# A change to a kernel

A Trainium2 kernel in raw Bass. Each change is traced through the code before it is run; then its result is given, and at the end why.

## The reference

~~~python
import numpy as np
import jax
import jax.numpy as jnp
def _softmax(x, axis=-1):
    return jax.nn.softmax(x, axis=axis)
def _gelu(x):
    return jax.nn.gelu(x, approximate=True)
def _silu(x):
    return jax.nn.silu(x)
def _sigmoid(x):
    return jax.nn.sigmoid(x)
def _layernorm(x, axis=-1, eps=1e-05):
    m = jnp.mean(x, axis=axis, keepdims=True)
    v = jnp.var(x, axis=axis, keepdims=True)
    return (x - m) / jnp.sqrt(v + eps)
def _scatter_add(tgt, idx, src, axis=0):
    return tgt.at[idx].add(src)
def _segment_sum(src, seg, n):
    return jax.ops.segment_sum(src, seg, n)
kernel_name = 'mk_adaln_d1_jaxref_r8_06bfbe'
def setup_inputs(seed: int=0):
    np.random.seed(seed)
    _w = jnp.asarray
    def _L0_attn_setup():
        import jax, jax.numpy as jnp
        import numpy as np
        B, S, HID = (2, 256, 128)
        NH, NKV, D = (16, 4, 64)
        SCALE = 1.0 / np.sqrt(D).astype(np.float32)
        SOFTCAP = 30.0
        WINDOW = 128
        NEG = -1e+30
        key = jax.random.key(seed)
        kx, kq, kk, kv, ko = jax.random.split(key, 5)
        std = 0.02
        return {'x': jax.random.normal(kx, (B, S, HID), jnp.float32), 'Wq': jax.random.normal(kq, (NH * D, HID), jnp.float32) * std, 'Wk': jax.random.normal(kk, (NKV * D, HID), jnp.float32) * std, 'Wv': jax.random.normal(kv, (NKV * D, HID), jnp.float32) * std, 'Wo': jax.random.normal(ko, (HID, NH * D), jnp.float32) * std}
    _L0_attn_in = _L0_attn_setup()
    def _L0_ffn_setup():
        import jax, jax.numpy as jnp
        import numpy as np
        def _moe_forward(x, Wg, W1, b1, W2, b2):
            B, S, H = x.shape
            E = Wg.shape[1]
            tokens = x.reshape(-1, H)
            T = tokens.shape[0]
            C = -(-T // E)
            logits = tokens @ Wg
            gates = jax.nn.softmax(logits, axis=-1)
            idx = jnp.argmax(gates, axis=1)
            mask1 = jax.nn.one_hot(idx, E, dtype=gates.dtype)
            locations1 = jnp.cumsum(mask1, axis=0) - 1.0
            mask1 = mask1 * (locations1 < C).astype(gates.dtype)
            loc_s = jnp.sum(locations1 * mask1, axis=1).astype(jnp.int32)
            gates1 = jnp.sum(gates * mask1, axis=1)
            loc_oh = jax.nn.one_hot(loc_s, C, dtype=gates.dtype)
            dispatch = mask1[:, :, None] * loc_oh[:, None, :]
            combine = gates1[:, None, None] * dispatch
            expert_in = jnp.einsum('tec,th->ech', dispatch, tokens)
            hidden = jax.nn.relu(jnp.einsum('ech,ehf->ecf', expert_in, W1) + b1[:, None, :])
            expert_out = jnp.einsum('ecf,efh->ech', hidden, W2) + b2[:, None, :]
            out = jnp.einsum('tec,ech->th', combine, expert_out)
            return out.reshape(B, S, H)
        key = jax.random.key(seed)
        ks = jax.random.split(key, 6)
        B, S, H, F, E = (4, 256, 128, 512, 8)
        x = jax.random.normal(ks[0], (B, S, H), dtype=jnp.float32)
        Wg = jax.random.normal(ks[1], (H, E), dtype=jnp.float32) * (1.0 / np.sqrt(H))
        W1 = jax.random.normal(ks[2], (E, H, F), dtype=jnp.float32) * (1.0 / np.sqrt(H))
        b1 = jnp.zeros((E, F), dtype=jnp.float32)
        W2 = jax.random.normal(ks[3], (E, F, H), dtype=jnp.float32) * (1.0 / np.sqrt(F))
        b2 = jnp.zeros((E, H), dtype=jnp.float32)
        return {'x': x, 'Wg': Wg, 'W1': W1, 'b1': b1, 'W2': W2, 'b2': b2}
    _L0_ffn_in = _L0_ffn_setup()
    _L0_c = _w((lambda *s: np.random.randn(*s).astype(np.float32) * 0.05)(4, 128))
    _L0_wmod = _w((lambda *s: np.random.randn(*s).astype(np.float32) * 0.05)(128, 6 * 128) * 128 ** (-0.5))
    _d = {'L0_attn_x': _L0_attn_in['x'], 'L0_attn_Wq': _L0_attn_in['Wq'], 'L0_attn_Wk': _L0_attn_in['Wk'], 'L0_attn_Wv': _L0_attn_in['Wv'], 'L0_attn_Wo': _L0_attn_in['Wo'], 'L0_ffn_Wg': _L0_ffn_in['Wg'], 'L0_ffn_W1': _L0_ffn_in['W1'], 'L0_ffn_b1': _L0_ffn_in['b1'], 'L0_ffn_W2': _L0_ffn_in['W2'], 'L0_ffn_b2': _L0_ffn_in['b2'], 'L0_c': _L0_c, 'L0_wmod': _L0_wmod}
    _x0 = _d['L0_attn_x']
    _d['L0_attn_x'] = jax.random.normal(jax.random.fold_in(jax.random.key(seed), 1), (4, 1024, 128), dtype=_x0.dtype)
    del _x0
    return _d
def reference(L0_attn_x, L0_attn_Wq, L0_attn_Wk, L0_attn_Wv, L0_attn_Wo, L0_ffn_Wg, L0_ffn_W1, L0_ffn_b1, L0_ffn_W2, L0_ffn_b2, L0_c, L0_wmod):
    def _L0_attn_ref(x, Wq, Wk, Wv, Wo):
        import jax, jax.numpy as jnp
        import numpy as np
        B, S, HID = (2, 256, 128)
        NH, NKV, D = (16, 4, 64)
        SCALE = 1.0 / np.sqrt(D).astype(np.float32)
        SOFTCAP = 30.0
        WINDOW = 128
        NEG = -1e+30
        b, s, _ = x.shape
        n_rep = NH // NKV
        q = (x @ Wq.T).reshape(b, s, NH, D)
        k = (x @ Wk.T).reshape(b, s, NKV, D)
        v = (x @ Wv.T).reshape(b, s, NKV, D)
        k = jnp.repeat(k, n_rep, axis=2)
        v = jnp.repeat(v, n_rep, axis=2)
        scores = jnp.einsum('bqhd,bkhd->bhqk', q, k) * SCALE
        scores = SOFTCAP * jnp.tanh(scores / SOFTCAP)
        i = jnp.arange(s)[:, None]
        j = jnp.arange(s)[None, :]
        mask = (j <= i) & (j > i - WINDOW)
        scores = jnp.where(mask, scores, NEG)
        p = jax.nn.softmax(scores, axis=-1)
        o = jnp.einsum('bhqk,bkhd->bqhd', p, v).reshape(b, s, NH * D)
        return o @ Wo.T
    def _L0_ffn_ref(x, Wg, W1, b1, W2, b2):
        import jax, jax.numpy as jnp
        import numpy as np
        def _moe_forward(x, Wg, W1, b1, W2, b2):
            B, S, H = x.shape
            E = Wg.shape[1]
            tokens = x.reshape(-1, H)
            T = tokens.shape[0]
            C = -(-T // E)
            logits = tokens @ Wg
            gates = jax.nn.softmax(logits, axis=-1)
            idx = jnp.argmax(gates, axis=1)
            mask1 = jax.nn.one_hot(idx, E, dtype=gates.dtype)
            locations1 = jnp.cumsum(mask1, axis=0) - 1.0
            mask1 = mask1 * (locations1 < C).astype(gates.dtype)
            loc_s = jnp.sum(locations1 * mask1, axis=1).astype(jnp.int32)
            gates1 = jnp.sum(gates * mask1, axis=1)
            loc_oh = jax.nn.one_hot(loc_s, C, dtype=gates.dtype)
            dispatch = mask1[:, :, None] * loc_oh[:, None, :]
            combine = gates1[:, None, None] * dispatch
            expert_in = jnp.einsum('tec,th->ech', dispatch, tokens)
            hidden = jax.nn.relu(jnp.einsum('ech,ehf->ecf', expert_in, W1) + b1[:, None, :])
            expert_out = jnp.einsum('ecf,efh->ech', hidden, W2) + b2[:, None, :]
            out = jnp.einsum('tec,ech->th', combine, expert_out)
            return out.reshape(B, S, H)
        return _moe_forward(x, Wg, W1, b1, W2, b2)
    x = L0_attn_x
    mod = (_silu(L0_c) @ L0_wmod).reshape(L0_c.shape[0], 6, 1, -1)
    sa, ca, ga, sb, cb, gb = (mod[:, 0], mod[:, 1], mod[:, 2], mod[:, 3], mod[:, 4], mod[:, 5])
    ga = (2 * (ga >= 0) - 1) * jnp.maximum(jnp.abs(ga), 0.25)
    gb = (2 * (gb >= 0) - 1) * jnp.maximum(jnp.abs(gb), 0.25)
    h = _layernorm(x, axis=-1) * (1 + ca) + sa
    x = x + ga * _L0_attn_ref(h, L0_attn_Wq, L0_attn_Wk, L0_attn_Wv, L0_attn_Wo)
    h = _layernorm(x, axis=-1) * (1 + cb) + sb
    x = x + gb * _L0_ffn_ref(h, L0_ffn_Wg, L0_ffn_W1, L0_ffn_b1, L0_ffn_W2, L0_ffn_b2)
    return x
_drawn_inputs = setup_inputs
def setup_inputs(seed=0):
    import zlib
    import numpy as np
    out = dict(_drawn_inputs(seed))
    spreads = {'L0_ffn_b1': (0.0, 0.8), 'L0_ffn_b2': (0.0, 0.8)}
    factors = {'L0_attn_Wq': 8.0, 'L0_attn_Wk': 8.0, 'L0_attn_Wv': 8.0, 'L0_attn_Wo': 8.0}
    for name, (base, spread) in spreads.items():
        noise = np.random.default_rng([zlib.crc32(name.encode()), seed]).standard_normal(out[name].shape)
        drawn = base * np.exp(spread * noise) if base else spread * noise
        out[name] = jnp.asarray(drawn.astype(out[name].dtype))
    for name, factor in factors.items():
        out[name] = (out[name] * factor).astype(out[name].dtype)
    return out
~~~

## The kernel

This version passes the check below. Parts that the changes do not touch are left out, as marked.

~~~python
from contextlib import ExitStack
import numpy as np
import concourse.bass as bass
from concourse import mybir
F32 = mybir.dt.float32
F32R = mybir.dt.float32r
BF16 = mybir.dt.bfloat16
I32 = mybir.dt.int32
U32 = mybir.dt.uint32
ALU = mybir.AluOpType
ACT = mybir.ActivationFunctionType
P = 128
BATCHES = 4
SEQ = 1024
HEADS, KV, D = 16, 4, 64
# ... lines 16 to 19 left out
EXPERTS, FF = 8, 512
FC = FF // P
TOKENS = BATCHES * SEQ
TILES = TOKENS // P
BATCH_TILES = SEQ // P
BLOCKS = TILES // 2
BT = 2 * P
CAP = TOKENS // EXPERTS
ST = CAP // P
# ... lines 29 to 42 stand in the diff
    ("k",): 4,
    ("logits", 0): 4, ("logits", 1): 2,
    ("pv", 0): 4, ("pv", 1): 4,
    ("q", 0): 4, ("q", 1): 5, ("q", 2): 5, ("q", 3): 3,
    ("sums", 0): 5, ("sums", 1): 0,
    ("v",): 1,
    ("wo",): 1,
# ... lines 50 to 53 left out
def is_tile(t):
    return 0 <= t < TILES
def in_turn(t):
    return 0 <= t < TILES - 2
def first(t):
    return t % BATCH_TILES == 0
def later_tiles(t):
    return t - (t + BATCH_TILES - 1) // BATCH_TILES
def mixes(t):
    return t // BATCH_TILES + 1 if t % VM_RING == 0 else t // VM_RING + 1
def merges(t, h):
    return 2 * later_tiles(t) + h + 1
def build(nc, x, wq, wk, wv, wo, wg, w1, b1, w2, b2, c, wmod, out):
    sorted_rows = nc.dram_tensor("sorted_rows", [EXPERTS * TOKENS, ROW], F32, kind="Internal").ap()
    mod_dram = nc.dram_tensor("mod_dram", [BATCHES, 3 * P], F32, kind="Internal").ap()
    ctx = ExitStack()
    with ctx:
        def sb(name, shape, dt=F32):
            return ctx.enter_context(nc.sbuf_tensor(name, shape, dt))
        def pb(name, shape):
            return ctx.enter_context(nc.psum_tensor(name, shape, F32))
        def sem(name):
            return ctx.enter_context(nc.semaphore(name))
        def sems(*names):
            return [sem(n) for n in names]
        x_sb = sb("x_sb", [P, TILES, P])
# ... lines 80 to 94 left out
        rows_at = sb("rows_at", [P, 2 * ST * ROW])
        xT = sb("xT", [P, 2, 2, CAP], F32R)
        WqH, WqL = sb("WqH", [P, HEADS * D], F32R), sb("WqL", [P, HEADS * D], F32R)
        WkH, WkL = sb("WkH", [P, KV * D], F32R), sb("WkL", [P, KV * D], F32R)
        WvH, WvL = sb("WvH", [P, KV * D], F32R), sb("WvL", [P, KV * D], F32R)
# ... lines 100 to 102 left out
        cT = sb("cT", [P, BATCHES])
# ... lines 104 to 120 left out
        PAY = sb("PAY", [P, PAY_RING, ROW])
# ... lines 122 to 130 left out
        zeros = sb("zeros", [P, P])
        ident = sb("ident", [P, P])
        before = sb("before", [P, P])
        earlier = YT[:, 0:P]
        earlier_b = sb("earlier_b", [P, P], BF16)
        ones_b = sb("ones_b", [P, P], BF16)
        ones32 = sb("ones32", [P, 32])
# ... lines 138 to 144 stand in the diff
            for i in range(wide.shape[1] // (ST * ROW)):
                rows.append(wide[:, i * ST * ROW:(i + 1) * ST * ROW].rearrange("p (s r) -> p s r", r=ROW))
        w2_at = [O[:, n // 2, n % 2, :] for n in range(4)] + [K[:, n, :, :].rearrange("p a b -> p (a b)") for n in range(2)] + [
            VD[:, 2 * n:2 * n + 2, :].rearrange("p a b -> p (a b)") for n in range(2)]
        w2_sb = [at.rearrange("p (c n) -> p c n", n=P) for at in w2_at]
        w1_sb = w_stage[:, :].rearrange("p (e f) -> p e f", e=EXPERTS)
        hidden = [PM[:, 2 * n:2 * n + 2, :].rearrange("p a (b s) -> p (a b) s", s=CAP) for n in range(2)]
        xTH, xTL = xT[:, 0, :, :], xT[:, 1, :, :]
        w1H, w1L = (w[:, :].rearrange("p (n f) -> p n f", n=2) for w in (WqH, WqL))
        b2_row = V[:, 0:4, :].rearrange("p a (b n) -> p (a b) n", n=P)
# ... lines 155 to 163 stand in the diff
        rows_in = [sem(f"rows_in{n}") for n in range(EXPERTS)]
        w2_in = [sem(f"w2_in{n}") for n in range(EXPERTS)]
        mixed_in = [sem(f"mixed_in{n}") for n in range(VM_RING)]
        final_out = [sem(f"final_out{n}") for n in range(2)]
        consts, banks_cleared, c_exped, c_plus, c_inverted, silu_done, columns_done, rows_done, mod_kept, sa_kept, ca_kept = sems(
            "consts", "banks_cleared", "c_exped", "c_plus", "c_inverted", "silu_done", "columns_done", "rows_done", "mod_kept", "sa_kept", "ca_kept")
        cb_kept, sign_done, size_done, gate_half, gates_kept, weights_h, weights_l = sems(
            "cb_kept", "sign_done", "size_done", "gate_half", "gates_kept", "weights_h", "weights_l")
        ga_signed, ga_kept, ga_sized, ga_half, ga_done = sems("ga_signed", "ga_kept", "ga_sized", "ga_half", "ga_done")
        stats1_done, mv1_done, var1_done, rstd1_done, minus1_done, shift1_done, normed1, x_turned, xh_done, xf_done, xl_done = sems(
            "stats1_done", "mv1_done", "var1_done", "rstd1_done", "minus1_done", "shift1_done", "normed1", "x_turned", "xh_done", "xf_done", "xl_done")
        k_projected, k_kept, v_projected, v_kept, vd_done = sems("k_projected", "k_kept", "v_projected", "v_kept", "vd_done")
        q_projected = [sem(f"q_projected{g}") for g in range(KV)]
        q_kept = [sem(f"q_kept{n}") for n in range(KV)]
        scored, merged, tanhed, exped, masked, pv_done, summed = sems(
            "scored", "merged", "tanhed", "exped", "masked", "pv_done", "summed")
        sums_turned, inverted, spread_done, scaled, oh_done, ol_done = sems(
            "sums_turned", "inverted", "spread_done", "scaled", "oh_done", "ol_done")
        wo_done, yT_kept, y_turned, x1_done, stats2_done, mv2_done, var2_done, rstd2_done = sems(
            "wo_done", "yT_kept", "y_turned", "x1_done", "stats2_done", "mv2_done", "var2_done", "rstd2_done")
        n_done, m_done, h2_done, h2_turned, h2_kept, logits_done, l_kept, top_done, at_done, neg_done = sems(
            "n_done", "m_done", "h2_done", "h2_turned", "h2_kept", "logits_done", "l_kept", "top_done", "at_done", "neg_done")
        one_done, seen_done, e_done, gate_done, g_done, placed, slot_done, slot_i_done, id_done = sems(
            "one_done", "seen_done", "e_done", "gate_done", "g_done", "placed", "slot_done", "slot_i_done", "id_done")
        rows_turned, xTH_kept, xTL_kept, w1H_kept, w1L_kept, up_done, relu_done, down_done, b2_added, g_scaled, x_added = sems(
            "rows_turned", "xTH_kept", "xTL_kept", "w1H_kept", "w1L_kept", "up_done", "relu_done", "down_done", "b2_added",
            "g_scaled", "x_added")
        more_scaled, more_done = sems("more_scaled", "more_done")
        stage_q = w_stage[:, 0:HEADS * D]
        stage_k = w_stage[:, HEADS * D:(HEADS + KV) * D]
        stage_v = w_stage[:, (HEADS + KV) * D:(HEADS + 2 * KV) * D]
        stage_m = w_stage[:, (HEADS + 2 * KV) * D:(HEADS + 2 * KV) * D + 6 * P]
# ... lines 196 to 207 stand in the diff
        last_banks = [turns[:, n, :] for n in (4, 5, 0, 1)]
        bank = {}
# ... lines 210 to 239 stand in the diff
                sp.wait_ge(v_kept, t // 2 + 1)
                if t >= VM_RING:
                    sp.wait_ge(pv_done, t - VM_RING + 1)
                for half, tile in enumerate((t, t - 1)):
                    sp.dma_start(VM[HALVES[half], t % VM_RING, :], V[HALVES[half], tile % V_RING, :]).then_inc(mixed_in[t % VM_RING], 16)
            def store_x(t):
                r = t % PAY_RING
                sp.wait_ge(x1_done, t + 1)
                sp.dma_start(out[t * P:(t + 1) * P, :], PAY[:, r, ROW_X:ROW_X + P]).then_inc(x1_out[r], 16)
            for e in range(-24, TILES - 14, 2):
                if is_tile(e + 23):
                    mix_v(e + 23)
                if is_tile(e + 14):
                    store_x(e + 14)
                if is_tile(e + 15):
# ... lines 255 to 260 stand in the diff
            sp.wait_ge(scored, 2 * TILES)
            for r in range(PAY_RING):
                sp.wait_ge(pay_out[r], 16 * (TILES // PAY_RING))
            for e in range(EXPERTS):
                if e == 0:
                    sp.dma_start(rows[e][:, :, 0:P], sorted_v[e][:, :, 0:P]).then_inc(rows_in[e], 16)
                    sp.dma_start(rows[e][:, :, P:ROW], sorted_v[e][:, :, P:ROW]).then_inc(row_rest_in, 16)
                    sp.wait_ge(oh_done, 2 * TILES)
                    sp.wait_ge(ol_done, 2 * TILES)
                    sp.wait_ge(summed, TILES)
                else:
                    sp.dma_start(rows[e], sorted_v[e]).then_inc(rows_in[e], 16)
                sp.dma_start(w2_sb[e], w2[e].rearrange("(c p) n -> p c n", p=P)).then_inc(w2_in[e], 16)
            for n in range(2):
                sp.wait_ge(final_out[n], 16 * ST * EXPERTS // 2)
        def program_pe(pe):
            freed = [None] * 6
            def take(*use):
# ... lines 279 to 284 left out
                bank[use] = turns[:, n, :]
                return n, bank[use]
            def take_two(*use):
# ... lines 288 to 291 left out
                bank[use] = turns[:, n:n + 2, :]
                return n, bank[use]
# ... lines 294 to 304 left out
            def project_k(k):
                n, ps = take("k", k)
                if k == 0:
                    pe.wait_ge(weights_l, SPLIT_K + 1)
                pe.wait_ge(xl_done, k + 1)
                for c_ in range(2):
                    w = slice(c_ * P, (c_ + 1) * P)
                    last = three_passes(ps[:, c_ * BT:(c_ + 1) * BT], WkH[:, w], WkL[:, w], XH[:, k % 2, :], XL[:, k % 2, :])
                last.then_inc(k_projected, 1)
                freed[n] = k_kept, k + 1
            def project_v(k):
                n, ps = take("v", k)
                if k == 0:
                    pe.wait_ge(weights_l, SPLIT_V + 1)
                pe.wait_ge(xl_done, k + 1)
                for j in range(2):
                    tok, dst = slice(j * P, (j + 1) * P), ps[:, j * BT:(j + 1) * BT]
                    pe.matmul(dst, XH[:, k % 2, tok], WvH[:, :], start=True, stop=False)
                    pe.matmul(dst, XL[:, k % 2, tok], WvH[:, :], start=False, stop=False)
                    last = pe.matmul(dst, XH[:, k % 2, tok], WvL[:, :], start=False, stop=True)
                last.then_inc(v_projected, 1)
                freed[n] = v_kept, k + 1
            def project_q(k, g):
                n, ps = take("q", k, g)
                if k == 0:
                    pe.wait_ge(weights_l, SPLIT_Q0 + 1 if g < 2 else SPLIT_Q1 + 1)
                pe.wait_ge(xl_done, k + 1)
                for a in range(2):
                    w = slice((2 * g + a) * P, (2 * g + a + 1) * P)
                    last = three_passes(ps[:, a * BT:(a + 1) * BT], WqH[:, w], WqL[:, w], XH[:, k % 2, :], XL[:, k % 2, :])
# ... lines 335 to 368 left out
            def attend(t):
# ... lines 370 to 372 left out
                def probabilities(p, rows, g, c):
                    return p[rows, (2 * t + g // 2) % P_RING, g % 2 * REP * P:(g % 2 + 1) * REP * P].rearrange(
# ... lines 375 to 411 left out
            def out_project(k):
                n, ps = take("wo", k)
                if k == 0:
                    pe.wait_ge(weights_l, SPLIT_O0 + 1)
# ... lines 416 to 431 left out
            def turn_h2(t):
                n, ps = take("h2", t)
                pe.wait_ge(h2_done, t + 1)
                pe.transpose(ps[:, 0:P], PAY[:, t % PAY_RING, ROW_H:ROW_H + P], ident[:, :]).then_inc(h2_turned, 1)
# ... lines 436 to 449 left out
            n, ps = take("columns")
            pe.wait_ge(banks_cleared, 1)
            pe.wait_ge(silu_done, 1)
            pe.wait_ge(wmod_in, 16)
            for j in range(3):
                last = pe.matmul(ps[:, 4 * j:4 * j + BATCHES], stage_m[:, j * P:(j + 1) * P], siluT[:, :], start=True, stop=True)
# ... lines 456 to 461 stand in the diff
            for e in range(-20, TILES - 8, 2):
                if in_turn(e + 10):
                    turn_h2(e + 10)
                if is_tile(e + 16):
                    project_q(e // 2 + 8, 1)
                    project_q(e // 2 + 8, 0)
# ... lines 468 to 515 left out
            n, ps = take("warm")
# ... lines 517 to 521 left out
            def turn_rows(e):
# ... lines 523 to 525 left out
                for s in range(ST):
                    last = pe.transpose(turn_banks[e % 2][:, s * P:(s + 1) * P], rows[e][:, s, ROW_H:ROW_H + P], ident[:, :])
# ... lines 528 to 548 left out
            def down_last():
# ... lines 550 to 552 left out
                for s in range(ST):
# ... lines 554 to 569 left out
        def program_act(act):
            def split_high(i):
                act.wait_ge(split_in[i], 16)
                act.activation(split[i][0], split[i][2], ACT.Copy).then_inc(weights_h, 1)
            def normalise1(t):
                k, j = divmod(t, 2)
                act.wait_ge(shift1_done, k + 1)
                if k:
                    act.wait_ge(x_turned, k)
                act.activation(XN[:, j * P:(j + 1) * P], x_sb[:, t, :], ACT.Identity, bias=shift1[:, t:t + 1],
                               scale=rstd1[:, t:t + 1]).then_inc(normed1, 1)
            def high_x(k):
                b = 2 * k // BATCH_TILES
                act.wait_ge(x_turned, k + 1)
                if k == 0:
                    act.wait_ge(ca_kept, 1)
                if k >= 2:
                    act.wait_ge(v_projected, k - 1)
                    act.wait_ge(k_projected, k - 1)
                    for g in range(KV):
                        act.wait_ge(q_projected[g], k - 1)
                act.activation(XH[:, k % 2, :], bank["x", k][:, 0:BT], ACT.Identity, bias=sa_col[:, b:b + 1],
                               scale=ca_col[:, b:b + 1]).then_inc(xh_done, 1)
            def keep_k(k):
# ... lines 594 to 596 left out
                act.activation(K[:, k % K_RING, :, :], bank["k", k].rearrange("p (c n) -> p c n", c=2), ACT.Copy).then_inc(k_kept, 1)
            def keep_v(k):
# ... lines 599 to 602 left out
                act.activation(V[:, r:r + 2, :], bank["v", k].rearrange("p (t n) -> p t n", t=2), ACT.Copy).then_inc(v_kept, 1)
            def keep_q(k, n):
# ... lines 605 to 607 left out
                act.activation(Q[:, k % Q_RING, 2 * n:2 * n + 2, :], bank["q", k, n].rearrange("p (c n) -> p c n", c=2),
# ... lines 609 to 631 left out
            def keep_y(k):
# ... lines 633 to 635 left out
                else:
                    act.wait_ge(consts, CONSTS)
                    act.wait_ge(ga_done, 1)
                b = 2 * k // BATCH_TILES
                act.activation(YT[:, :], bank["wo", k][:, 0:BT], ACT.Copy, scale=ga_col[:, b:b + 1]).then_inc(yT_kept, 1)
            def keep_h2(t):
                act.wait_ge(h2_turned, t + 1)
                if t:
                    act.wait_ge(logits_done, t)
                act.activation(h2T[:, :], bank["h2", t][:, 0:P], ACT.Copy).then_inc(h2_kept, 1)
            def gate_row(t):
# ... lines 647 to 653 stand in the diff
                               scale=gate[:, t:t + 1]).then_inc(g_done, 1)
            def exp_gate(t):
                act.wait_ge(neg_done, t + 1)
                if t:
# ... lines 658 to 669 stand in the diff
                if is_tile(e + 10):
                    expose(e + 10, 1)
                if is_tile(e + 9):
# ... lines 673 to 679 stand in the diff
                if is_tile(e + 11):
                    weigh(e + 11, 0)
                if is_tile(e + 12):
                    keep_q(e // 2 + 6, 0)
                if is_tile(e + 11):
                    expose(e + 11, 0)
                if is_tile(e + 12):
# ... lines 687 to 692 left out
                    gate_row(e + 5)
                if e == -12:
                    split_high(SPLIT_O1)
                    split_high(SPLIT_O0)
                if is_tile(e + 12):
                    keep_v(e // 2 + 6)
                if in_turn(e + 6):
# ... lines 700 to 708 stand in the diff
                if is_tile(e + 8):
                    keep_y(e // 2 + 4)
                if in_turn(e + 7):
                    keep_h2(e + 7)
                if in_turn(e + 6):
                    gate_row(e + 6)
# ... lines 715 to 732 left out
            def split_w1(e):
                if e >= 2:
                    act.wait_ge(up_done, FC * (e - 1))
                act.activation(w1H[:, e % 2, :], w1_sb[:, e, :], ACT.Copy).then_inc(w1H_kept, 1)
            def high_rows(e):
                act.wait_ge(rows_turned, e + 1)
                if e >= 2:
                    act.wait_ge(up_done, FC * (e - 1))
                act.activation(xTH[:, e % 2, :], turn_banks[e % 2], ACT.Copy).then_inc(xTH_kept, 1)
            def relu(e):
                if e >= 2:
                    act.wait_ge(down_done, 2 * (e - 1))
# ... lines 745 to 751 stand in the diff
            split_w1(1)
            high_rows(0)
            relu(0)
            high_rows(1)
            for e in range(1, EXPERTS - 1):
                relu(e)
                split_w1(e + 1)
                high_rows(e + 1)
            relu(EXPERTS - 1)
        def program_dve(dve):
            def split_low(i):
# ... lines 763 to 769 stand in the diff
            def gather1(t):
                dve.wait_ge(stats1_done, t + 1)
                dve.bn_aggr(mv1[:, t, :], stats1[:, t % 2, :]).then_inc(mv1_done, 1)
            def full_x(k):
                b = 2 * k // BATCH_TILES
                x_ps = bank["x", k][:, 0:BT]
                dve.wait_ge(xh_done, k + 1)
                dve.tensor_scalar(x_ps, x_ps, ca_col[:, b:b + 1], sa_col[:, b:b + 1], ALU.mult, ALU.add).then_inc(xf_done, 1)
            def low_x(k):
                dve.wait_ge(xf_done, k + 1)
                dve.tensor_tensor(XL[:, k % 2, :], bank["x", k][:, 0:BT], XH[:, k % 2, :].bitcast(F32), ALU.subtract).then_inc(xl_done, 1)
            def merge(t, h):
# ... lines 782 to 784 left out
                dve.copy_predicated(own[:, :, :].rearrange("p a (r n) -> p (a r) n", n=P),
                                    before[:, :].bitcast(U32).unsqueeze(1).to_broadcast([P, 2 * REP, P]),
                                    bank["before", t, h].rearrange("p a (r n) -> p (a r) n", n=P)).then_inc(merged, 1)
            def turn_sums(t):
# ... lines 789 to 791 left out
                dve.transpose(sumsT[:, :], bank["sums", t]).then_inc(sums_turned, 1)
# ... lines 793 to 797 left out
            def spread(t):
# ... lines 799 to 801 left out
                dve.transpose(R[:, :].rearrange("p (c n) -> p c n", n=32),
                              RS[:, :].unsqueeze(2).to_broadcast([P, HEADS, 32])).then_inc(spread_done, 1)
            def scale(t, c):
# ... lines 805 to 809 left out
                inverse = R[:, :].rearrange("p (r n) -> p r n", n=P)[:, :, HALVES[c]].unsqueeze(1).to_broadcast([P, 2, REP, HALF])
                dve.tensor_tensor(O[:, t % 2, c, :].rearrange("p (x r n) -> p x r n", x=2, n=HALF),
                                  bank["pv", t][:, c, :].rearrange("p (x r n) -> p x r n", x=2, n=HALF), inverse, ALU.mult).then_inc(scaled, 1)
            def add_x(t):
                r = t % PAY_RING
                dve.wait_ge(y_turned, t + 1)
# ... lines 816 to 823 stand in the diff
                if t:
                    dve.wait_ge(mv2_done, t)
                dve.bn_stats(stats2[:, :], PAY[:, t % PAY_RING, ROW_X:ROW_X + P]).then_inc(stats2_done, 1)
            def gather2(t):
                dve.wait_ge(stats2_done, t + 1)
                dve.bn_aggr(mv2[:, t, :], stats2[:, :]).then_inc(mv2_done, 1)
            def normalise2(t):
                dve.wait_ge(rstd2_done, t + 1)
                dve.tensor_scalar(bank["y", t][:, P:2 * P], PAY[:, t % PAY_RING, ROW_X:ROW_X + P], mv2[:, t, 0:1], rstd2[:, t:t + 1],
                                  ALU.subtract, ALU.mult).then_inc(n_done, 1)
            def modulate2(t):
                n = bank["y", t][:, P:2 * P]
                dve.wait_ge(n_done, t + 1)
                if t == 0:
                    dve.wait_ge(mod_in, 16)
                dve.tensor_tensor(n, n, mod[:, t // BATCH_TILES, 1, :], ALU.mult).then_inc(m_done, 1)
            def shift2(t):
                dve.wait_ge(m_done, t + 1)
                dve.tensor_tensor(PAY[:, t % PAY_RING, ROW_H:ROW_H + P], bank["y", t][:, P:2 * P], mod[:, t // BATCH_TILES, 0, :],
                                  ALU.add).then_inc(h2_done, 1)
            def keep_logits(t):
                dve.wait_ge(logits_done, t + 1)
                dve.tensor_copy(logits[:, t, :], bank["logits", t][:, 0:EXPERTS]).then_inc(l_kept, 1)
# ... lines 847 to 858 left out
            def locate(t):
# ... lines 860 to 862 left out
                dve.tensor_tensor_reduce(out=prod8[:, :], in0=bank["count", t][:, 0:EXPERTS], in1=onehot[:, t, :], scale=1.0,
                                         scalar=0.0, op0=ALU.mult, op1=ALU.add, accum_out=slot[:, t:t + 1]).then_inc(slot_done, 1)
            def prepare_silu():
                dve.wait_ge(c_exped, 1)
                dve.tensor_scalar(c_e[:, :], c_e[:, :], 1.0, None, ALU.add).then_inc(c_plus, 1)
                dve.wait_ge(c_plus, 1)
                dve.reciprocal(c_r[:, :], c_e[:, :]).then_inc(c_inverted, 1)
                dve.wait_ge(c_inverted, 1)
                dve.tensor_tensor(siluT[:, :], cT[:, :], c_r[:, :], ALU.mult).then_inc(silu_done, 1)
            def keep_columns():
                col = bank["columns",]
# ... lines 874 to 879 stand in the diff
                dve.scalar_tensor_tensor(ga_size[:, :], ga_col[:, :], -1.0, col[:, 8:8 + BATCHES], ALU.mult, ALU.max).then_inc(ga_sized, 1)
                dve.wait_ge(ga_signed, 1)
                dve.wait_ge(ga_sized, 1)
                dve.scalar_tensor_tensor(ga_size[:, :], ga_size[:, :], 0.25, ga_sign[:, :], ALU.max, ALU.mult).then_inc(ga_half, 1)
                dve.wait_ge(ga_half, 1)
                dve.tensor_scalar(ga_col[:, :], ga_size[:, :], 2.0, None, ALU.mult).then_inc(ga_done, 1)
            def prepare_mod():
                gate_b = mod3[:, 2, :]
                dve.wait_ge(mod_kept, 1)
                dve.tensor_scalar(mod3[:, 1, :], mod3[:, 1, :], 1.0, None, ALU.add).then_inc(cb_kept, 1)
                dve.tensor_scalar(sign_b, gate_b, 0.0, 0.5, ALU.is_ge, ALU.subtract).then_inc(sign_done, 1)
                dve.scalar_tensor_tensor(size_b, gate_b, -1.0, gate_b, ALU.mult, ALU.max).then_inc(size_done, 1)
                dve.wait_ge(sign_done, 1)
                dve.wait_ge(size_done, 1)
                dve.scalar_tensor_tensor(size_b, size_b, 0.25, sign_b, ALU.max, ALU.mult).then_inc(gate_half, 1)
                dve.wait_ge(gate_half, 1)
                dve.tensor_scalar(gate_b, size_b, 2.0, None, ALU.mult).then_inc(gates_kept, 1)
            dve.memset(turns[:, 0:4, :], 0.0).then_inc(banks_cleared, 1)
            prepare_silu()
            for e in range(-24, TILES - 6, 2):
                if in_turn(e + 6):
                    negate(e + 6)
                if e == -10:
                    split_low(SPLIT_O1)
                    split_low(SPLIT_O0)
# ... lines 905 to 946 left out
                    measure1(e + 23)
                if is_tile(e + 11):
                    scale(e + 11, 0)
                    scale(e + 11, 1)
                if is_tile(e + 13):
                    merge(e + 13, 0)
# ... lines 953 to 965 stand in the diff
                    invert_gate(e + 7)
                if in_turn(e + 9):
                    measure2(e + 9)
                if in_turn(e + 7):
                    locate(e + 7)
                if in_turn(e + 9):
# ... lines 972 to 1003 left out
            def low_w1(e):
                dve.wait_ge(w1H_kept, e + 1)
                dve.tensor_tensor(w1L[:, e % 2, :], w1_sb[:, e, :], w1H[:, e % 2, :].bitcast(F32), ALU.subtract).then_inc(w1L_kept, 1)
# ... lines 1007 to 1009 left out
            def finish(e):
                for pair in range(2):
                    n = 2 * e + pair + 1
                    tiles = slice(2 * pair, 2 * pair + 2)
                    dst, rw = done_rows[e % 2][:, tiles, :], rows[e][:, tiles, :]
                    dve.wait_ge(down_done, n)
                    if e == 0:
                        dve.wait_ge(b2_in, 16)
                        dve.wait_ge(row_rest_in, 16)
                    if e >= 2:
                        dve.wait_ge(final_out[e % 2], 16 * ST * (e // 2))
                    dve.tensor_tensor(dst, down_banks[pair][:, 0:2 * P].rearrange("p (s d) -> p s d", s=2),
                                      b2_row[:, e, :].unsqueeze(1).to_broadcast([P, 2, P]), ALU.add).then_inc(b2_added, 1)
                    dve.wait_ge(b2_added, n)
                    dve.tensor_tensor(dst, dst, rw[:, :, ROW_G:ROW_G + P], ALU.mult).then_inc(g_scaled, 1)
                    dve.wait_ge(g_scaled, n)
                    dve.tensor_tensor(dst, dst, rw[:, :, ROW_X:ROW_X + P], ALU.add).then_inc(x_added, 1)
            def prepare_last():
                rw, more = rows[EXPERTS - 1], VM[:, 0:2, :].rearrange("p a (b n) -> p (a b) n", n=P)
                dve.wait_ge(rows_in[EXPERTS - 1], 16)
                dve.tensor_tensor(more, rw[:, :, ROW_G:ROW_G + P], b2_row[:, EXPERTS - 1, :].unsqueeze(1).to_broadcast([P, ST, P]),
                                  ALU.mult).then_inc(more_scaled, 1)
                dve.wait_ge(more_scaled, 1)
                dve.tensor_tensor(more, more, rw[:, :, ROW_X:ROW_X + P], ALU.add).then_inc(more_done, 1)
            def finish_last():
# ... lines 1035 to 1037 left out
                dve.wait_ge(final_out[e % 2], 16 * ST * (e // 2))
                for s in range(ST):
                    dst = done_rows[e % 2][:, s, :]
                    dve.wait_ge(down_done, 2 * e + s + 1)
                    dve.tensor_tensor(dst, last_banks[s][:, 0:P], rows[e][:, s, ROW_G:ROW_G + P],
# ... lines 1043 to 1051 left out
                low_rows(e + 1)
                finish(e - 1)
            prepare_last()
            finish(EXPERTS - 2)
            finish_last()
        def program_pool(pool):
            pool.memset(zeros[:, :], 0.0).then_inc(consts, 1)
# ... lines 1059 to 1065 stand in the diff
            pool.affine_select(out=before[:, :], in_=zeros[:, :], compare_op=ALU.is_ge, fill=1.0, base=0,
# ... lines 1067 to 1077 stand in the diff
            def rstd1_of(k):
                s = slice(2 * k, 2 * k + 2)
                pool.wait_ge(mv1_done, 2 * k + 2)
                pool.tensor_scalar(var1[:, s], mv1[:, s, 1], EPS, 1.0, ALU.add, ALU.mult).then_inc(var1_done, 1)
                pool.tensor_scalar(minus1[:, s], mv1[:, s, 0], -1.0, None, ALU.mult).then_inc(minus1_done, 1)
                pool.wait_ge(var1_done, k + 1)
                pool.tensor_tensor(rstd1[:, s], var1[:, s], neg_half[:, :], ALU.pow).then_inc(rstd1_done, 1)
# ... lines 1085 to 1121 left out
                pool.tensor_copy(slot_i[:, t:t + 1], slot[:, t:t + 1]).then_inc(slot_i_done, 1)
            def add_seen(t):
                pool.wait_ge(one_done, t + 1)
                if t:
                    pool.wait_ge(seen_done, t)
                pool.tensor_tensor(seen[:, t + 1, :], seen[:, t, :], onehot[:, t, :], ALU.add).then_inc(seen_done, 1)
            def name_row(t):
# ... lines 1129 to 1139 stand in the diff
                pool.indirect_dma_start(sorted_rows, bass.IndirectOffsetOnAxis(ap=slot_i[:, t:t + 1], axis=0), PAY[:, r, :], None,
                                        bounds_check=EXPERTS * TOKENS - 1, oob_is_err=False).then_inc(pay_out[r], 16)
            for e in range(-16, TILES - 4, 2):
                if is_tile(e + 9):
                    mask(e + 9, 1)
                if in_turn(e + 6):
                    rstd2_of(e + 6)
# ... lines 1147 to 1194 left out
            for r in range(PAY_RING):
                pool.wait_ge(x1_out[r], 16 * (TILES // PAY_RING))
            for e in range(EXPERTS):
                for pair in range(2):
                    if e < EXPERTS - 1:
                        pool.wait_ge(x_added, 2 * e + pair + 1)
                    for s in (2 * pair, 2 * pair + 1):
                        if e == EXPERTS - 1:
                            pool.wait_ge(x_added, 2 * e + s + 1)
                        pool.indirect_dma_start(
                            out, bass.IndirectOffsetOnAxis(ap=rows[e][:, s, ROW_ID:ROW_ID + 1].bitcast(I32), axis=0),
# ... lines 1206 to 1212 left out
def kernel(L0_attn_x, L0_attn_Wq, L0_attn_Wk, L0_attn_Wv, L0_attn_Wo, L0_ffn_Wg, L0_ffn_W1, L0_ffn_b1,
# ... lines 1214 to 1217 left out
    arrays = {
        "x": ascon(L0_attn_x).reshape(TOKENS, P),
        "wq": ascon(np.transpose(np.reshape(L0_attn_Wq, (2, 2, REP, D, P)), (4, 0, 2, 1, 3))).reshape(P, HEADS * D),
# ... lines 1221 to 1224 left out
        "w1": ascon(L0_ffn_W1),
# ... lines 1226 to 1229 left out
        "wmod": ascon(L0_wmod),
# ... lines 1231 to 1237 left out
~~~

## The check

Each version is built for the chip and then run in the instruction-level simulator with its race detector on. The run must end, and the outputs must be finite and agree with the reference within bounds. A version can fail by a data race, a semaphore race, a deadlock, NaN or inf, wrong values, a read of memory that it has not written, or a refusal by the build. The simulator fills memory that was never written with NaN and refuses most reads of bytes that still belong to an earlier tile.

## Change 1, to the kernel above

~~~diff
--- before.py
+++ after.py
@@ -29,14 +29,15 @@
 HALF = P // 2
 B = 32
 HALVES = (slice(0, HALF), slice(HALF, P))
-ROW_H, ROW_G, ROW_X, ROW_ID, ROW = 0, P, 2 * P, 3 * P, 400
+ROW_H, ROW_ID, ROW_G, ROW_X, ROW = 0, P, P + 4, 2 * P + 4, 3 * P + 4
 NO_TOKEN = 1 << 20
+W1_TILE = 8
 K_RING, Q_RING, V_RING, VD_RING, VM_RING, P_RING, PAY_RING = 3, 2, 6, 4, 4, 4, 4
 LAST = TILES - 1
 LAST_TWO = (TILES - 2, TILES - 1)
 OF_TILES = ("before", "pv", "sums", "y", "h2", "logits", "count")
 HOME = {
-    ("warm",): 5, ("columns",): 0, ("rows",): 1,
+    ("warm",): 5, ("columns",): 0, ("rows",): 2,
     ("before", 0, 0): 2, ("before", 0, 1): 2, ("before", 1, 0): 2, ("before", 1, 1): 1,
     ("count", 0): 2, ("count", 1): 1,
     ("h2", 0): 4, ("h2", 1): 4,
@@ -138,7 +139,7 @@
         neg_half = sb("neg_half", [P, 2])
         iota8i, iota8 = sb("iota8i", [P, EXPERTS], I32), sb("iota8", [P, EXPERTS])
         tok_id = sb("tok_id", [P, TILES], I32)
-        empty_row = PAY[:, PAY_RING - 1, :]
+        empty_row = sb("empty_row", [P, ROW])
         rows = []
         for wide in (rows_at[:, :], x_sb[:, :, :].rearrange("p a b -> p (a b)"),
                      Q[:, :, :, :].rearrange("p a b c -> p (a b c)"), PR[:, :, :].rearrange("p a b -> p (a b)")):
@@ -155,9 +156,10 @@
         done_rows = [at[:, :].rearrange("p (s d) -> p s d", s=ST) for at in (sumsT, R)]
         own = pb("own", [P, 2, REP * P])
         turns = pb("turns", [P, 6, 512])
+        x_first = sem("x_first")
         x_in = [sem(f"x_in{b}") for b in range(BATCHES)]
-        wk_in, wv_in, wq_in, c_in, wmod_in, wo_in, w1_in, b2_in, rest_in, mod_in = sems(
-            "wk_in", "wv_in", "wq_in", "c_in", "wmod_in", "wo_in", "w1_in", "b2_in", "rest_in", "mod_in")
+        wk_in, wv_in, wq0_in, wq1_in, c_in, wmod_in, wmod2_in, wo_in, w1_in, b2_in, rest_in, mod_in = sems(
+            "wk_in", "wv_in", "wq0_in", "wq1_in", "c_in", "wmod_in", "wmod2_in", "wo_in", "w1_in", "b2_in", "rest_in", "mod_in")
         mod_out, empty_in, row_rest_in = sems("mod_out", "empty_in", "row_rest_in")
         pay_out = [sem(f"pay_out{n}") for n in range(PAY_RING)]
         x1_out = [sem(f"x1_out{n}") for n in range(PAY_RING)]
@@ -196,12 +198,12 @@
         stage_o = w_stage[:, EXPERTS * FF - HEADS * D:EXPERTS * FF].rearrange("p (i n) -> p i n", n=P)
         QH = HEADS * D // 2
         split = (
-            (WkH[:, :], WkL[:, :], stage_k), (WqH[:, :QH], WqL[:, :QH], stage_q[:, :QH]), (WvH[:, :], WvL[:, :], stage_v),
-            (WqH[:, QH:], WqL[:, QH:], stage_q[:, QH:]),
+            (WkH[:, :], WkL[:, :], stage_k), (WqH[:, QH:], WqL[:, QH:], stage_q[:, QH:]),
+            (WqH[:, :QH], WqL[:, :QH], stage_q[:, :QH]), (WvH[:, :], WvL[:, :], stage_v),
             (WoH[:, REP:, :], WoL[:, REP:, :], stage_o[:, REP:, :]), (WoH[:, :REP, :], WoL[:, :REP, :], stage_o[:, :REP, :]))
-        SPLIT_K, SPLIT_Q0, SPLIT_V, SPLIT_Q1, SPLIT_O1, SPLIT_O0 = range(6)
-        split_in = (wk_in, wq_in, wv_in, wq_in, wo_in, wo_in)
-        CONSTS = 14
+        SPLIT_K, SPLIT_Q1, SPLIT_Q0, SPLIT_V, SPLIT_O1, SPLIT_O0 = range(6)
+        split_in = (wk_in, wq1_in, wq0_in, wv_in, wo_in, wo_in)
+        CONSTS = 15
         turn_banks = [turns[:, n, :] for n in (0, 1)]
         up_banks = [own[:, 0, :], own[:, 1, :], turns[:, 2, :], turns[:, 3, :]]
         down_banks = [turns[:, n, :] for n in (4, 5)]
@@ -210,30 +212,32 @@
         def program_sp(sp):
             x_v = x.rearrange("(b t p) d -> b p t d", t=BATCH_TILES, p=P)
             sorted_v = sorted_rows.rearrange("(e n p) r -> e p n r", e=EXPERTS, p=P)[:, :, 0:ST, :]
-            sp.dma_start(x_sb[:, 0:BATCH_TILES, :], x_v[0]).then_inc(x_in[0], 16)
-            sp.dma_start(cT[:, :], c).then_inc(c_in, 16)
-            sp.dma_start(stage_m, wmod).then_inc(wmod_in, 16)
+            sp.dma_start(x_sb[:, 0:2, :], x_v[0][:, 0:2, :]).then_inc(x_first, 16)
             sp.dma_start(stage_k, wk).then_inc(wk_in, 16)
+            sp.dma_start(stage_q[:, QH:], wq[:, QH:]).then_inc(wq1_in, 16)
+            sp.dma_start(stage_q[:, :QH], wq[:, :QH]).then_inc(wq0_in, 16)
             sp.dma_start(stage_v, wv).then_inc(wv_in, 16)
-            sp.dma_start(stage_q, wq).then_inc(wq_in, 16)
+            sp.dma_start(x_sb[:, 2:BATCH_TILES, :], x_v[0][:, 2:BATCH_TILES, :]).then_inc(x_in[0], 16)
+            sp.wait_ge(consts, CONSTS)
+            for e in range(EXPERTS):
+                sp.dma_start(sorted_v[e], empty_row[:, :].unsqueeze(1).to_broadcast([P, ST, ROW])).then_inc(empty_in, 16)
             for b in range(1, BATCHES):
                 sp.dma_start(x_sb[:, b * BATCH_TILES:(b + 1) * BATCH_TILES, :], x_v[b]).then_inc(x_in[b], 16)
             sp.dma_start(stage_o, wo.rearrange("p (i n) -> p i n", n=P)).then_inc(wo_in, 16)
             sp.dma_start(Wg[:, :], wg).then_inc(rest_in, 16)
             sp.dma_start(b1_col[:, :, :], b1).then_inc(rest_in, 16)
-            sp.wait_ge(consts, CONSTS)
-            for e in range(EXPERTS):
-                sp.dma_start(sorted_v[e], empty_row.unsqueeze(1).to_broadcast([P, ST, ROW])).then_inc(empty_in, 16)
             sp.wait_ge(cb_kept, 1)
             sp.wait_ge(gates_kept, 1)
             sp.dma_start(mod_dram, mod3_flat).then_inc(mod_out, 16)
             sp.wait_ge(mod_out, 16)
             sp.dma_start(mod[:, :, :, :].rearrange("p b j n -> p (b j n)"),
                          mod_dram.rearrange("b n -> (b n)").unsqueeze(0).to_broadcast([P, BATCHES * 3 * P])).then_inc(mod_in, 16)
-            sp.wait_ge(weights_l, len(split))
-            sp.wait_ge(columns_done, 1)
-            sp.wait_ge(rows_done, 1)
-            sp.dma_start(w1_sb, w1.rearrange("e h f -> h e f")).then_inc(w1_in, 16)
+            def load_w1(e):
+                if e == 0:
+                    sp.wait_ge(weights_l, len(split))
+                    sp.wait_ge(columns_done, 1)
+                    sp.wait_ge(rows_done, 1)
+                sp.dma_start(w1_sb[:, e, :], w1[e]).then_inc(w1_in, 16)
             def mix_v(t):
                 if first(t):
                     return
@@ -255,6 +259,8 @@
                     store_x(e + 15)
                 if is_tile(e + 24):
                     mix_v(e + 24)
+                if W1_TILE <= e + 14 < W1_TILE + 2 * EXPERTS:
+                    load_w1((e + 14 - W1_TILE) // 2)
             sp.wait_ge(pv_done, TILES)
             sp.dma_start(b2_row, b2.unsqueeze(0).to_broadcast([P, EXPERTS, P])).then_inc(b2_in, 16)
             sp.wait_ge(empty_in, 16 * EXPERTS)
@@ -456,6 +462,7 @@
             last.then_inc(columns_done, 1)
             freed[n] = ga_sized, 1
             n, ps = take("rows")
+            pe.wait_ge(wmod2_in, 16)
             pe.matmul(ps[0:BATCHES, 0:3 * P], siluT[:, :], stage_m[:, 3 * P:6 * P], start=True, stop=True).then_inc(rows_done, 1)
             freed[n] = mod_kept, 1
             pe.wait_ge(consts, CONSTS)
@@ -647,7 +654,6 @@
                 act.wait_ge(gate_done, t + 1)
                 if t == 0:
                     act.wait_ge(mod_in, 16)
-                    act.wait_ge(empty_in, 16 * EXPERTS)
                 if t >= PAY_RING:
                     act.wait_ge(pay_out[t % PAY_RING], 16 * (t // PAY_RING))
                 act.activation(PAY[:, t % PAY_RING, ROW_G:ROW_G + P], mod[:, t // BATCH_TILES, 2, :], ACT.Copy,
@@ -658,12 +664,18 @@
                     act.wait_ge(e_done, t)
                 act.activation(e8[:, :], logits[:, t, :], ACT.Exp, bias=neg_top[:, t:t + 1],
                                accum_out=e_sum[:, t:t + 1]).then_inc(e_done, 1)
+            act.dma_start(cT[:, :], c).then_inc(c_in, 16)
+            act.dma_start(stage_m[:, 0:3 * P], wmod[:, 0:3 * P]).then_inc(wmod_in, 16)
+            act.dma_start(stage_m[:, 3 * P:6 * P], wmod[:, 3 * P:6 * P]).then_inc(wmod2_in, 16)
             act.wait_ge(c_in, 16)
             act.activation(c_e[:, :], cT[:, :], ACT.Exp, scale=-1.0).then_inc(c_exped, 1)
             split_high(SPLIT_K)
+            normalise1(0)
+            normalise1(1)
+            split_high(SPLIT_Q1)
+            high_x(0)
             split_high(SPLIT_Q0)
             split_high(SPLIT_V)
-            split_high(SPLIT_Q1)
             act.wait_ge(rows_done, 1)
             act.activation(mod3_flat, bank["rows",][0:BATCHES, 0:3 * P], ACT.Copy).then_inc(mod_kept, 1)
             for e in range(-18, TILES - 4, 2):
@@ -673,7 +685,7 @@
                     high_o(e + 9, 0)
                 if in_turn(e + 6):
                     keep_h2(e + 6)
-                if is_tile(e + 14):
+                if is_tile(e + 14) and e + 14 > 1:
                     high_x(e // 2 + 7)
                 if is_tile(e + 12):
                     keep_q(e // 2 + 6, 1)
@@ -700,9 +712,9 @@
                     exp_gate(e + 6)
                 if is_tile(e + 11):
                     expose(e + 11, 1)
-                if is_tile(e + 16):
+                if is_tile(e + 16) and e + 16 > 1:
                     normalise1(e + 16)
-                if is_tile(e + 17):
+                if is_tile(e + 17) and e + 17 > 1:
                     normalise1(e + 17)
                 if is_tile(e + 12):
                     weigh(e + 12, 0)
@@ -745,7 +757,7 @@
                 for f in range(FC):
                     act.wait_ge(up_done, FC * e + f + 1)
                     act.activation(hidden[e % 2][:, f, :], up_banks[f], ACT.Relu, bias=b1_col[:, e, f:f + 1]).then_inc(relu_done, 1)
-            act.wait_ge(w1_in, 16)
+            act.wait_ge(w1_in, 16 * EXPERTS)
             act.wait_ge(rest_in, 32)
             act.wait_ge(masked, 2 * TILES)
             split_w1(0)
@@ -763,7 +775,7 @@
                 dve.wait_ge(weights_h, i + 1)
                 dve.tensor_tensor(split[i][1], split[i][2], split[i][0].bitcast(F32), ALU.subtract).then_inc(weights_l, 1)
             def measure1(t):
-                dve.wait_ge(x_in[t // BATCH_TILES], 16)
+                dve.wait_ge(x_first if t < 2 else x_in[t // BATCH_TILES], 16)
                 if t >= 2:
                     dve.wait_ge(mv1_done, t - 1)
                 dve.bn_stats(stats1[:, t % 2, :], x_sb[:, t, :]).then_inc(stats1_done, 1)
@@ -816,8 +828,6 @@
                 if t >= PAY_RING:
                     dve.wait_ge(pay_out[r], 16 * (t // PAY_RING))
                     dve.wait_ge(x1_out[r], 16 * (t // PAY_RING))
-                elif t == 0:
-                    dve.wait_ge(empty_in, 16 * EXPERTS)
                 dve.tensor_tensor(PAY[:, r, ROW_X:ROW_X + P], bank["y", t][:, 0:P], x_sb[:, t, :], ALU.add).then_inc(x1_done, 1)
             def measure2(t):
                 dve.wait_ge(x1_done, t + 1)
@@ -874,6 +884,8 @@
                 dve.wait_ge(columns_done, 1)
                 dve.tensor_copy(sa_col[:, :], col[:, 0:BATCHES]).then_inc(sa_kept, 1)
                 dve.tensor_scalar(ca_col[:, :], col[:, 4:4 + BATCHES], 1.0, None, ALU.add).then_inc(ca_kept, 1)
+            def keep_gate():
+                col = bank["columns",]
                 dve.tensor_scalar(ga_sign[:, :], col[:, 8:8 + BATCHES], 0.0, 0.5, ALU.is_ge, ALU.subtract).then_inc(ga_signed, 1)
                 dve.tensor_copy(ga_col[:, :], col[:, 8:8 + BATCHES]).then_inc(ga_kept, 1)
                 dve.wait_ge(ga_kept, 1)
@@ -953,13 +965,15 @@
                 if e == -16:
                     keep_columns()
                     split_low(SPLIT_K)
-                    split_low(SPLIT_Q0)
-                    split_low(SPLIT_V)
                     split_low(SPLIT_Q1)
-                    prepare_mod()
                 if is_tile(e + 16):
                     full_x(e // 2 + 8)
                     low_x(e // 2 + 8)
+                if e == -16:
+                    split_low(SPLIT_Q0)
+                    split_low(SPLIT_V)
+                    keep_gate()
+                    prepare_mod()
                 if in_turn(e + 9):
                     add_x(e + 9)
                 if in_turn(e + 7):
@@ -1059,7 +1073,8 @@
             pool.memset(ones32[:, :], 1.0).then_inc(consts, 1)
             pool.memset(ones_b[:, :], 1.0).then_inc(consts, 1)
             pool.memset(neg_half[:, :], -0.5).then_inc(consts, 1)
-            pool.memset(PAY[:, :, :], 0.0).then_inc(consts, 1)
+            pool.memset(PAY[:, :, ROW_ID:ROW_G], 0.0).then_inc(consts, 1)
+            pool.memset(empty_row[:, :], 0.0).then_inc(consts, 1)
             pool.wait_ge(consts, 1)
             pool.affine_select(out=ident[:, :], in_=zeros[:, :], compare_op=ALU.not_equal, fill=1.0, base=0,
                                pattern=[[-1, P]], channel_multiplier=1).then_inc(consts, 1)
@@ -1067,11 +1082,11 @@
                                pattern=[[1, P]], channel_multiplier=-1).then_inc(consts, 1)
             pool.affine_select(out=earlier, in_=zeros[:, :], compare_op=ALU.is_ge, fill=1.0, base=0,
                                pattern=[[-1, P]], channel_multiplier=1).then_inc(consts, 1)
-            pool.wait_ge(consts, 5)
+            pool.wait_ge(consts, 6)
             pool.memset(empty_row[:, ROW_ID:ROW_ID + 1].bitcast(I32), NO_TOKEN).then_inc(consts, 1)
             pool.iota(iota8i[:, :], pattern=[[1, EXPERTS]], base=0, channel_multiplier=0).then_inc(consts, 1)
             pool.iota(tok_id[:, :], pattern=[[P, TILES]], base=0, channel_multiplier=1).then_inc(consts, 1)
-            pool.wait_ge(consts, 10)
+            pool.wait_ge(consts, 11)
             pool.tensor_copy(iota8[:, :], iota8i[:, :]).then_inc(consts, 1)
             pool.tensor_scalar(seen[:, 0, :], iota8i[:, :], float(TOKENS // P), None, ALU.mult).then_inc(consts, 1)
             pool.tensor_copy(earlier_b[:, :], earlier).then_inc(consts, 1)
@@ -1129,11 +1144,11 @@
                 r = t % PAY_RING
                 if t >= PAY_RING:
                     pool.wait_ge(pay_out[r], 16 * (t // PAY_RING))
-                else:
-                    pool.wait_ge(empty_in, 16 * EXPERTS)
                 pool.tensor_copy(PAY[:, r, ROW_ID:ROW_ID + 1].bitcast(I32), tok_id[:, t:t + 1]).then_inc(id_done, 1)
             def scatter(t):
                 r = t % PAY_RING
+                if t == 0:
+                    pool.wait_ge(empty_in, 16 * EXPERTS)
                 pool.wait_ge(id_done, t + 1)
                 pool.wait_ge(slot_i_done, t + 1)
                 pool.wait_ge(g_done, t + 1)
~~~

### Trace

1. Hunks in order.
 - Layout: `ROW_H, ROW_ID, ROW_G, ROW_X, ROW` become 0, 128, 132, 260, 388 (they were 0, 384, 128, 256, 400). `W1_TILE = 8` is new. `("rows",)` moves from PSUM bank 1 to bank 2.
 - `empty_row` becomes its own tile instead of `PAY` slot 3.
 - Semaphores: `x_first`, `wq0_in`, `wq1_in`, `wmod2_in` are new; `wq_in` goes.
 - `split` order becomes K, Q1, Q0, V, O1, O0; `CONSTS` is 15.
 - SP: x and wq loads split, empty rows earlier, w1 as eight loads inside the loop.
 - PE: wait on `wmod2_in`.
 - ACT: `empty_in` wait gone, three DMAs added, normalise1(0), normalise1(1) and high_x(0) hoisted, `w1_in` wait is 128.
 - DVE: `x_first`, `empty_in` wait gone, `keep_gate` split out, split_low reordered around full_x and low_x.
 - Pool: memsets, counts, `empty_in` wait moved to `scatter`.

2. Row layout. H is 0..127, ID strip 128..131, G 132..259, X 260..387; they tile 388 columns without overlap. Views per buffer: `ST * ROW` = 1552. `rows_at` holds 2*1552, so 2 views. `x_sb` has 4096 columns, 4096 // 1552 = 2, as 4096 // 1600 was. A wide buffer of 4096 columns still gives 2. Each view ends below where it did before. Expert 0 loads `0:P` and `P:ROW`; H is in the first part, and ID, G and X in the second, awaited by `dve.wait_ge(row_rest_in, 16)`. The final scatter reads ID after `x_added`, which follows that wait. Closed.

3. Is every byte of a `PAY` row written before `scatter`? H by `shift2`, G by `gate_row`, X by `add_x`, column 128 by `name_row`, and 129..131 by `pool.memset(PAY[:, :, ROW_ID:ROW_G], 0.0)`. Yes, for all four ring slots. `empty_row` is wholly memset and its ID is then written.

4. Pool counts. Six memsets (zeros, ones32, ones_b, neg_half, PAY strip, empty_row) give 6; three affine_selects 9; ID memset 10; iota8i 11; tok_id 12; three conversions 15. `wait_ge(consts, 6)` covers the empty_row memset before its ID is overwritten. `wait_ge(consts, 11)` covers iota8i and `earlier`. `CONSTS = 15` agrees.

5. `name_row(t)` for t < 4 lost the `empty_in` wait, which also ordered it after the `tok_id` iota and the strip memset. The Trainium skill, on the GPSIMD engine, says consecutive Pool instructions are not a barrier across cores; here each partition's ID and strip are local to one core, yet the detector may want a semaphore. Is there another order? PE does `pe.wait_ge(consts, CONSTS)` before its loop. Its scores feed ACT's exp, and Pool's `mask` works on that result. The call place of `name_row` is left out, but `mask` is called with e+9 while the routing calls sit near e+6. The order therefore very probably comes through `mask`. The conclusion leans on an unseen call position, so a small risk remains.

6. Empty rows against the scatter into `sorted_rows`. SP waits `consts` 15, then issues eight DMAs on `empty_in`. Pool's first scatter has `pool.wait_ge(empty_in, 16 * EXPERTS)`: the total 128 of all eight, so no partial count can meet it. Later scatters follow on the same queue. The `gate_row` and `add_x` waits protected `PAY` slot 3 as the DMA source and the whole-PAY memset; neither touches G or X any more. Closed.

7. Split order. `weights_h` by ACT: K 1, Q1 2, Q0 3, V 4, then O1, O0 at e = -12. DVE: K, Q1, later Q0, V, then O1, O0 at e = -10, each waiting i+1. `split_in` pairs wk, wq1, wq0, wv, wo, wo with those. PE waits 3 for g < 2 (columns below 512, Q0), 2 for g >= 2 (Q1), and 4 for V. All agree.

8. Is there a cycle at the start? ACT: exp of c, K, normalise1(0), normalise1(1), Q1, high_x(0), Q0, V, then the `rows` copy. normalise1(0) needs `shift1_done` 1, which comes from Pool after DVE's `mv1_done` 2, and DVE waits only `x_first` for tiles 0 and 1. high_x(0) needs x_turned 1 and ca_kept 1. ca_kept comes from keep_columns at DVE e = -16, which needs columns_done. PE's columns need silu_done, which comes from the first ACT op, and `wmod_in`, whose DMA ACT issued first. DVE's split_low(Q1) needs weights_h 2, issued before high_x(0). DVE full_x(0) then waits xh_done 1, and Q0 and V follow. PE's project_q(0,1) waits weights_l 3, which follows low_x(0), and x(0) must by then be turned. No printed line makes a cycle.

9. PSUM banks in that start. Rows in bank 2 are freed by mod_kept, which now follows high_x(0); columns in bank 0 are freed by ga_sized, which now follows low_x(0). If `("x", ...)` for k = 0 had home 0 or 2, `take` would make PE wait behind its own result and deadlock. The homes of x and y are left out. Printed homes place in bank 2 only "before" and "count", both needed much later than mod_kept. Bank 0 prints only `("sums", 1)`, so an x there cannot be excluded by a printed line; this is the chief remaining doubt, not a shown fault. Bank 2 is inside `turns[:, 0:4, :]`, and PE has waited `banks_cleared`.

10. keep_gate reads bank 0 after DVE's earlier `columns_done` wait; PE may reuse the bank only at ga_sized, whose op is the last reader of `col`. ga_kept, ga_signed and ga_sized are still awaited inside. prepare_mod waits mod_kept, which ACT reaches after V.

11. ACT loop guards. `e + 14 > 1` drops only k = 0 at e = -14; `e + 16 > 1` and `e + 17 > 1` drop only tiles 0 and 1 at e = -16. normalise1(2) at e = -14 waits x_turned 1 before rewriting `XN`. Nothing is done twice or skipped.

12. x loads. `x_first` covers tiles 0 and 1, `x_in[0]` tiles 2..7, each one DMA. measure1(1) uses x_first and measure1(2) x_in[0]. `add_x` is on DVE after these. The stage_m halves 0:384 and 384:768 match the columns and rows matmuls, with `pe.wait_ge(wmod2_in, 16)` before the second. The Trainium skill on DMA names ACT as an HWDGE issuer for plain copies, so those three DMAs are legal.

13. w1. The loop runs e = -24..16; the condition holds for e = -6..8, giving indices 0..7. Index 0 waits weights_l 6, columns_done and rows_done, so every printed reader of `w_stage` is done. ACT waits 128, the full total of eight. DVE low_w1 follows `w1H_kept`. SP reaches e = -6 with O0 split at DVE e = -10, so the wait closes. SP's earlier cb_kept and gates_kept waits come after x_in[1..3] and wo are issued, so DVE is not starved.

14. Weighing. Counts, layout, DMA totals and start order are consistent. The riskiest new access is high_x(0) ahead of the split of Q0, closed by keep_columns standing before full_x(0) on DVE and by Q1 standing before high_x(0) on ACT. The remaining doubts are the unseen home of x (a deadlock) and the unseen place of `name_row` (a race); neither is shown. The forecast is a pass.

Verdict before the run: it passes the check (chance of passing: 77 in 100).

### Result

The version passed the check.

## Why change 1 passed

A near version produced NaN or inf:

~~~text
NonfiniteError: sorted_rows has 1280 nan elements, 0.6443298969072164%
~~~

From that version to this one:

~~~diff
--- before.py
+++ after.py
@@ -140,5 +140,5 @@
         iota8i, iota8 = sb("iota8i", [P, EXPERTS], I32), sb("iota8", [P, EXPERTS])
         tok_id = sb("tok_id", [P, TILES], I32)
-        empty_row = sb("empty_row", [P, ROW_G])
+        empty_row = sb("empty_row", [P, ROW])
         rows = []
         for wide in (rows_at[:, :], x_sb[:, :, :].rearrange("p a b -> p (a b)"),
@@ -219,4 +219,7 @@
             sp.dma_start(stage_v, wv).then_inc(wv_in, 16)
             sp.dma_start(x_sb[:, 2:BATCH_TILES, :], x_v[0][:, 2:BATCH_TILES, :]).then_inc(x_in[0], 16)
+            sp.wait_ge(consts, CONSTS)
+            for e in range(EXPERTS):
+                sp.dma_start(sorted_v[e], empty_row[:, :].unsqueeze(1).to_broadcast([P, ST, ROW])).then_inc(empty_in, 16)
             for b in range(1, BATCHES):
                 sp.dma_start(x_sb[:, b * BATCH_TILES:(b + 1) * BATCH_TILES, :], x_v[b]).then_inc(x_in[b], 16)
@@ -224,7 +227,4 @@
             sp.dma_start(Wg[:, :], wg).then_inc(rest_in, 16)
             sp.dma_start(b1_col[:, :, :], b1).then_inc(rest_in, 16)
-            sp.wait_ge(consts, CONSTS)
-            for e in range(EXPERTS):
-                sp.dma_start(sorted_v[e][:, :, 0:ROW_G], empty_row[:, :].unsqueeze(1).to_broadcast([P, ST, ROW_G])).then_inc(empty_in, 16)
             sp.wait_ge(cb_kept, 1)
             sp.wait_ge(gates_kept, 1)
~~~

The riskiest place is a slot among the first 512 of an expert that no token takes: `scatter` never writes that row, yet SP loads `sorted_v[e]` whole. Only the empty-row DMA fills it, so source and destination must span all `ROW` = 388 columns. Here `empty_row = sb("empty_row", [P, ROW])` is memset to zero, SP waits `consts` 15, and `sp.dma_start(sorted_v[e], empty_row[:, :].unsqueeze(1).to_broadcast([P, ST, ROW]))` writes the row. `pool.wait_ge(empty_in, 16 * EXPERTS)` in `scatter` keeps real rows after all eight fills.

The near version filled only `0:ROW_G`, columns 0 to 131, leaving G and X, 256 columns, unwritten in untaken slots. Its message fits: 1280 = 5 × 256, and 1280 is 0.6443% of 198656 = 128 × 4 × 388, one whole-row load. The message names no load; likely it was one of an expert after 0, since expert 0 loads in two parts and its second is only 128 × 4 × 260 = 133120. The slot count of five is inferred from the arithmetic.

The deciding rule is the checker's: memory never written holds NaN. Moving the fill ahead of the other x loads does not bear on that message; `consts` is awaited in both versions.

The trace in hindsight. Steps 3, 4 and 6 decided it: full rows, a wholly cleared `empty_row`, and 128 on `empty_in` before the first scatter. None of them says that untaken slots depend on the fill for G and X, so the real risk was closed only in part.

Step 9 is false: "Printed homes place in bank 2 only "before" and "count"". `("logits", 1): 2` is printed too.

Step 5 guessed at the left-out call of `name_row`; `pool.wait_ge(consts, 11)` already covers the strip memset, the fifth increment, while `tok_id` is the twelfth. Step 9 left the homes of x open. The pass settles both doubts for the simulator only; a chip run is not run.

To carry over. When a change narrows or moves the fill of a DRAM buffer whose rows are only partly overwritten by an indirect scatter, check that the fill still covers every column that later whole-row loads read in rows no scatter reaches.
